# A change to a kernel

A Trainium2 kernel in raw Bass. Each change is traced through the code before it is run; then its result is given, and at the end why.

## The inputs

From the reference program:

~~~python
kernel_name = 'mk_dlrm_tower_d1_rec_r8_e8f7d6'
~~~

The reference program's inputs, by name, type and shape:

~~~text
dense_ctx: float32 [2048, 16]
ids: int32 [2048, 26]
tbl_0: float32 [1250, 32]
tbl_1: float32 [125000, 32]
tbl_2: float32 [1000, 32]
tbl_3: float32 [1250, 32]
tbl_4: float32 [1250, 32]
tbl_5: float32 [12500, 32]
tbl_6: float32 [12500, 32]
tbl_7: float32 [1250, 32]
tbl_8: float32 [125000, 32]
tbl_9: float32 [1250, 32]
tbl_10: float32 [1000, 32]
tbl_11: float32 [1250, 32]
tbl_12: float32 [12500, 32]
tbl_13: float32 [125000, 32]
tbl_14: float32 [1250, 32]
tbl_15: float32 [12500, 32]
tbl_16: float32 [1250, 32]
tbl_17: float32 [1250, 32]
tbl_18: float32 [125000, 32]
tbl_19: float32 [125000, 32]
tbl_20: float32 [1250, 32]
tbl_21: float32 [12500, 32]
tbl_22: float32 [12500, 32]
tbl_23: float32 [1250, 32]
tbl_24: float32 [1250, 32]
tbl_25: float32 [1250, 32]
W_top1: float32 [272, 512]
b_top1: float32 [512]
W_top2: float32 [512, 256]
b_top2: float32 [256]
W_top3: float32 [256, 1]
L0_rec_W1: float32 [128, 26, 26]
L0_rec_b1: float32 [128]
L0_rec_W2: float32 [128, 128, 26]
L0_rec_b2: float32 [128]
~~~

## The kernel

This version passes the check below. Parts that the changes do not touch are left out, as marked.

~~~python
from contextlib import ExitStack
import concourse.bass as bass
from concourse import mybir
P = 128
BATCH, FIELDS, DIM = 2048, 26, 32
TILES = BATCH // P
QUADS = P // DIM
DENSE, HID1, HID2 = 16, 512, 256
M1, M2 = HID1 // P, HID2 // P
HOT = [20, 23, 24, 25, 2, 10]
ORDER = [f for f in range(FIELDS) if f not in HOT] + HOT
HOTS = len(HOT)
COLD = FIELDS - HOTS
HOT_P, HOT_CHUNKS = 125, 10
HOT_CHUNKS_OF = [10, 10, 10, 10, 8, 8]
ROUNDS = [range(0, 3), range(3, 6)]
PARTS = 3
FIRST_HOT = 1
STACK = [(0, 0, 0), (DENSE, 1, 0), (2 * DENSE, 2, 0), (64, 0, 1), (64 + DENSE, 1, 1), (96, 0, 2)]
STACK_ROWS = 96 + DENSE
HALF = FIELDS // 2
K0, L0, U0, V0 = 0, 4, 8, 9
GROUP_OF = [(K0, L0), (L0, U0), (U0, V0), (V0, HALF)]
BLOCK = 32
WITHIN = sum((b - a) * (b - a + 1) // 2 for a, b in GROUP_OF)
KL, KLU = (L0 - K0) * (U0 - L0), U0 - K0
KEPT = KL + KLU
ACROSS = HALF * (HALF + 1) // 2 - WITHIN
ONE_AT, X_AT = WITHIN, BLOCK
E_AT = BLOCK + ACROSS
ROWS = [E_AT + HALF, E_AT]
BASE = [0, ROWS[0]]
PAIRS = ROWS[0] + ROWS[1]
COLS = FIELDS + 1
C_ONE, C_B = HALF, HALF + 1
AT_HALF = [0, C_B]
OWN_BLOCKS = HALF + HALF - U0
OWN_SLOTS = OWN_BLOCKS // 2
S_0, S_1, S_OWN = 0, HALF + 1, 2 * (HALF + 1)
NSLOT = S_OWN + OWN_SLOTS
SLOT_ONE = [S_0, S_1 + HALF]
TERMS_W = [(b - a) * (HALF - (b - a)) for a, b in GROUP_OF]
TERMS_X = [(U0 - L0) * (HALF - U0) + HALF - V0, (L0 - K0) * (HALF - U0) + HALF - V0, KLU * (HALF - V0), 0]
TERMS = [w + x for w, x in zip(TERMS_W, TERMS_X)]
SPEC = [TERMS[0], TERMS[1], TERMS[2] + KEPT, TERMS[3] + KEPT]
AT_OWN = [ROWS[1], ROWS[0]]
AT_FH = [c + WITHIN for c in AT_OWN]
COMMON = [c + HALF * HALF for c in AT_FH]
WPACK = [[SPEC[g] + COMMON[n] + SPEC[g + 1] for g in (0, 2)] for n in range(2)]
WPACK_AT = [[0, WPACK[0][0]], [sum(WPACK[0]), sum(WPACK[0]) + WPACK[1][0]]]
WPACK_ALL = sum(WPACK[0]) + sum(WPACK[1])
HR = DIM // 2
GR = 8
GROUPS = DIM // GR
GPH = GROUPS // 2
RW = 512 // 4
GX = [P, 2 + 2 * HALF, HALF]
GX_AT = [0, ROWS[1], ROWS[0]]
GX_FIRST = [0, GX[0], GX[0] + GX[1]]
Z1_ROWS = [ROWS[0] + GX[2], ROWS[1] + GX[1]]
RING = 5
YS = 4
CROSS = [(0, (L0, U0), (K0, L0)), (KL, (U0, V0), (K0, U0)), (KEPT, (V0, HALF), (K0, V0))]
def group(q):
    return [g for g, (a, b) in enumerate(GROUP_OF) if a <= q < b][0]
def bank_columns(n, g):
    return (SPEC[g], 0) if g % 2 == 0 else (0, COMMON[n])
def within_row(q):
    row = 0
    for a, b in GROUP_OF:
        if q < b:
            return row + (q - a) * (q - a + 1) // 2, a
        row += (b - a) * (b - a + 1) // 2
def others(g):
    a, b = GROUP_OF[g]
    cut = [(0, a, 0), (b, OWN_SLOTS, a), (max(b, OWN_SLOTS), HALF, max(b, OWN_SLOTS) - (b - a))]
    if a >= OWN_SLOTS:
        cut = [(0, a, 0)]
    return [r for r in cut if r[0] < r[1]]
def own_block(n, i):
    return i % OWN_SLOTS, 2 * n + i // OWN_SLOTS
def wait(engine, sem, count):
    if count > 0:
        engine.wait_ge(sem, count)
def build(nc, ap, tables, out):
    f32, bf16, f16, i32 = mybir.dt.float32, mybir.dt.bfloat16, mybir.dt.float16, mybir.dt.int32
    ALU, ACT = mybir.AluOpType, mybir.ActivationFunctionType
    ctx = ExitStack()
    with ctx:
        def sb(name, shape, dt=f32):
            return ctx.enter_context(nc.sbuf_tensor(name, shape, dt))
        def pb(name, shape):
            return ctx.enter_context(nc.psum_tensor(name, shape, f32))
        def sem(name):
            return ctx.enter_context(nc.semaphore(name))
        idx_all = sb("idx_all", [P, TILES, FIELDS], i32)
        gathered = sb("gathered", [P, RING, FIELDS * DIM])
        et = [sb(f"et{p}", [P, DIM, COLS]) for p in range(2)]
        bd = [sb(f"bd{p}", [P, DIM, QUADS, COLS]) for p in range(2)]
        prod = [sb(f"prod{h}", [P, HR, PAIRS]) for h in range(2)]
        tt = [sb(f"tt{p}", [P, NSLOT, P]) for p in range(2)]
        gx = [sb(f"gx{p}", [P, P]) for p in range(2)]
        cw = sb("cw", [P, 2 * HALF + OWN_SLOTS, P])
        wz1 = sb("wz1", [P, 3, P])
        z = sb("z", [P, 2, P])
        h1 = sb("h1", [P, M1, P])
# ... lines 107 to 116 left out
        ident = sb("ident", [P, P])
        hot_table = sb("hot_table", [HOT_P, HOTS, HOT_CHUNKS, PARTS, DIM], bf16)
        one_hot = sb("one_hot", [P, HOT_CHUNKS, HOTS, P], bf16)
        row_i = sb("row_i", [HOT_P, HOT_CHUNKS], i32)
        row_no = sb("row_no", [HOT_P, HOT_CHUNKS])
        ids_i = sb("ids_i", [TILES, HOTS * P], i32)
        ids_h = sb("ids_h", [TILES, HOTS * P], f16)
        ids_b = [sb(f"ids_b{p}", [HOT_P, HOTS, P + 2], f16) for p in range(2)]
        cb_own = sb("cb_own", [P, OWN_SLOTS, QUADS, BLOCK])
        uv_mem = sb("uv_mem", [P, 2 * (HALF - U0) * max(TERMS[2:])])
        oh_mem = one_hot[:, :, :, :].rearrange("p c j s -> p (c j s)").bitcast(f32)
        cb_all = oh_mem[:, 0:2 * HALF * ROWS[0]].rearrange("p (n d c) -> p n d c", n=2, d=HALF)
        cb = [cb_all[:, n, :, 0:ROWS[n]] for n in range(2)]
        cb_own_flat = cb_own[:, :, :, :].rearrange("p s i c -> p s (i c)")
        w2t = bd[1][:, :, :, :].rearrange("p r q s -> p (r q s)")[:, 0:P * FIELDS].rearrange("p (d h) -> p d h", h=P)
        wpack_all = gathered[:, 2:5, :].rearrange("p b f -> p (b f)")[:, 0:WPACK_ALL]
        wpack = [[wpack_all[:, WPACK_AT[n][i]:WPACK_AT[n][i] + WPACK[n][i]] for i in range(2)] for n in range(2)]
        tt0_mem = tt[0][:, :, :].rearrange("p s b -> p (s b)")
        wpack_t = tt0_mem[:, 0:WPACK_ALL]
        HOT_F = HOTS * HOT_CHUNKS * DIM
        hot_n = tt0_mem[0:HOT_P, WPACK_ALL:WPACK_ALL + HOT_F].rearrange("p (j c d) -> p j c d", j=HOTS, d=DIM)
        at = WPACK_ALL + HOT_F
        dense_flat = tt0_mem[:, at:at + TILES * DENSE]
        dense_n = dense_flat.rearrange("p (t f) -> p t f", f=DENSE)
        at += TILES * DENSE
        dense_part = [tt0_mem[:, at:at + TILES * DENSE].bitcast(bf16)[:, i * TILES * DENSE:(i + 1) * TILES * DENSE]
                      .rearrange("p (t f) -> p t f", f=DENSE) for i in range(2)]
        at += TILES * DENSE
        wz1_t = tt0_mem[:, at:at + 3 * P].rearrange("p (i h) -> p i h", h=P)
        assert at + 3 * P <= NSLOT * P
        wd = h1[:, :, :].rearrange("p m s -> p (m s)")[0:STACK_ROWS, :]
        dense_s = prod[1][:, :, :].rearrange("p r c -> p (r c)")[:, 0:TILES * STACK_ROWS].rearrange(
            "p (t f) -> p t f", f=STACK_ROWS)
# ... lines 150 to 155 left out
        def fold_own(x0, x1, c0, c1):
            if x0 < U0:
                return fold_kl[:, :, x0:x1, c0:c1]
            return fold_uv[:, :, x0 - U0:x1 - U0, c0:c1]
        ids_d = nc.dram_tensor("hot_ids_16", (TILES, HOTS * P), f16, kind="Internal").ap()
        ps_t = [pb(f"ps_t{n}", [P, 1024]) for n in range(2)]
# ... lines 162 to 173 left out
        cw_bank = [ps_z, ps_1, ps_2]
        s_idx, s_pack, s_w2, s_dense = sem("s_idx"), sem("s_pack"), [sem("s_w2a"), sem("s_w2b")], sem("s_dense")
        s_wz, s_hot, s_ids, s_wd, s_top = sem("s_wz"), sem("s_hot"), sem("s_ids"), sem("s_wd"), sem("s_top")
        s_ident0, s_ident, s_rows = sem("s_ident0"), sem("s_ident"), sem("s_rows")
        s_parts = sem("s_parts")
        s_ids_d = sem("s_ids_d")
        s_packed = sem("s_packed")
        s_wz_added = sem("s_wz_added")
        s_ones = sem("s_ones")
        s_prodc = sem("s_prodc")
        s_zero = sem("s_zero")
        s_own0 = sem("s_own0")
        s_dn_ps, s_dn_ev = sem("s_dn_ps"), sem("s_dn_ev")
        s_base_ps, s_base_ev = sem("s_base_ps"), sem("s_base_ev")
        s_fold = sem("s_fold")
        s_cw_ps, s_cw_ev = sem("s_cw_ps"), sem("s_cw_ev")
        s_hot_parts = sem("s_hot_parts")
        s_wparts = sem("s_wparts")
        s_b2 = sem("s_b2")
        ids_ready = [sem(f"ids_ready{p}") for p in range(2)]
        gather_done = [[sem(f"gather_done{b}{n}") for n in range(2)] for b in range(RING)]
        et_done = sem("et_done")
# ... lines 196 to 211 left out
        MOVED = 16 * (HALF + 1)
        DENSE_TURNS = [range(t, t + 4) for t in range(0, TILES, 4)]
# ... lines 214 to 216 left out
        N_PIECES = len(pieces)
        CW_TURNS = [range(*r) for r in ((0, 3), (3, 6), (6, 9), (9, 13), (13, 16), (16, 19), (19, 22), (22, 25), (25, 26),
                                        (26, 29), (29, 32), (32, 35))]
        OWN_TURN = 9
        LAST = TILES - 1
        def hot_count(t):
            return t - FIRST_HOT + 1
        def gathers_of(t, n):
            whole = HALF if n == 0 else HALF
            cold = HALF if n == 0 else HALF - HOTS
            return sum(whole if u < FIRST_HOT else cold for u in range(t % RING, t + 1, RING))
        block = ctx.enter_context(nc.Block())
        @block.sync
        def _(sp):
            sp.dma_start(idx_all[:, :, :], ap["idx"]).then_inc(s_idx, 16)
            sp.dma_start(wpack_all, ap["wa"]).then_inc(s_pack, 16)
            sp.dma_start(wpack_t, ap["wb"]).then_inc(s_pack, 16)
            for i in range(2):
                ds = slice(i * HALF, (i + 1) * HALF)
                sp.dma_start(w2t[:, ds, :], ap["w2t"][:, ds, :]).then_inc(s_w2[i], 16)
            sp.dma_start(hot_n, ap["hot"]).then_inc(s_hot, 16)
            sp.dma_start(ids_i[:, :], ap["hot_ids"]).then_inc(s_ids, 16)
            sp.dma_start(wz1[:, :, :], ap["za"]).then_inc(s_wz, 16)
            sp.dma_start(wz1_t, ap["zb"]).then_inc(s_wz, 16)
            sp.dma_start(wd, ap["wd"]).then_inc(s_wd, 16)
            sp.dma_start(small[:, :], ap["small"]).then_inc(s_top, 16)
            sp.dma_start(wt1[:, :, :], ap["wt1"]).then_inc(s_top, 16)
            sp.dma_start(wt2[:, :, :], ap["wt2"]).then_inc(s_top, 16)
            def spread_ids(t):
                for i in range(2):
                    wait(sp, one_hot_ready[i], hot_count(t - 2))
                sp.dma_start(ids_b[t % 2][:, :, 0:P], ids_d[t:t + 1, :].rearrange("a (j s) -> a j s", s=P)
                             .partition_broadcast(HOT_P).rearrange("p a j s -> p (a j) s")
                             ).then_inc(ids_ready[t % 2], 16)
            def move_gx(t):
                p, k = t % 2, t // 2
                sp.wait_ge(t_copied[0], GROUPS * (t + 1))
                wait(sp, z_done, t - 1)
                places = [gx[p], tt[p][:, SLOT_ONE[1], :], tt[p][:, SLOT_ONE[0], :]]
                for i, place in enumerate(places):
                    row, end = GX_FIRST[i], GX_FIRST[i] + GX[i]
                    while row < end:
                        d, a = row // HALF, row % HALF
                        count, at = min(HALF - a, end - row), GX_AT[i] + row - GX_FIRST[i]
                        sp.dma_start(place[at:at + count, :],
                                     tt[p][E_AT + a:E_AT + a + count, S_0 + 1 + d, :]).then_inc(gx_ready[p], 16)
                        row += count
            def store_y(t):
                sp.wait_ge(y_ready, t + 1)
                sp.dma_start(out[t * P:(t + 1) * P, :].rearrange("b a -> a b"), y[:, t % YS, :]).then_inc(s_out[t % YS], 16)
            sp.wait_ge(s_hot_parts, 1)
            sp.dma_start(ids_d, ids_h[:, :]).then_inc(s_ids_d, 16)
            sp.wait_ge(s_ids_d, 16)
            spread_ids(1)
            spread_ids(2)
            for t in range(TILES):
                if t + 3 < TILES:
                    spread_ids(t + 3)
                move_gx(t)
                if t >= 3:
                    store_y(t - 3)
            for t in range(TILES - 3, TILES):
                store_y(t)
            for i in range(YS):
                sp.wait_ge(s_out[i], 16 * (TILES // YS))
        @block.gpsimd
        def _(pool):
            nc.gpsimd.memset(ident[:, :], 0.0).then_inc(s_ident0, 1)
            pool.wait_ge(s_ident0, 1)
            nc.gpsimd.affine_select(out=ident[:, :], in_=ident[:, :], compare_op=ALU.not_equal, fill=1.0, base=0,
                                    pattern=[[-1, P]], channel_multiplier=1).then_inc(s_ident, 1)
            nc.gpsimd.iota(row_i[:, :], pattern=[[HOT_P, HOT_CHUNKS]], base=0, channel_multiplier=1
                           ).then_inc(s_rows, 1)
            pool.wait_ge(s_idx, 16)
            for t in range(TILES):
                b = t % RING
                if t == 2:
                    pool.wait_ge(s_base_ps, FIELDS)
                wait(pool, et_done, 2 * (t - RING + 1))
                for f in range(FIELDS if t < FIRST_HOT else COLD):
                    pool.indirect_dma_start(
                        out=gathered[:, b, f * DIM:(f + 1) * DIM], out_offset=None, in_=tables[f],
                        in_offset=bass.IndirectOffsetOnAxis(ap=idx_all[:, t, f:f + 1], axis=0),
                    ).then_inc(gather_done[b][f // HALF], 16)
        @block.vector
        def _(dve):
            nc.vector.memset(dense_s, 0.0).then_inc(s_parts, 1)
            for p in range(2):
                last = nc.vector.memset(et[p][:, :, C_ONE:C_ONE + 1], 1.0)
            last.then_inc(s_ones, 1)
            nc.vector.memset(cb_own[:, :, :, WITHIN:], 0.0)
            slot = own_block(0, HALF)[0]
            nc.vector.memset(cb_own[:, slot:, 1::2, KEPT:WITHIN], 0.0)
            nc.vector.memset(cb_own[:, slot:slot + V0 - U0, 1::2, KL:KEPT], 0.0).then_inc(s_own0, 1)
            dve.wait_ge(s_dense, 16)
            nc.vector.tensor_copy(dense_part[0], dense_n).then_inc(s_parts, 1)
            dve.wait_ge(s_parts, 2)
            for row, part, _ in STACK:
                if part == 0:
                    nc.vector.tensor_copy(dense_s[:, :, row:row + DENSE], dense_part[0])
            nc.vector.tensor_tensor(dense_n, dense_n, dense_part[0], ALU.subtract).then_inc(s_parts, 1)
            dve.wait_ge(s_parts, 3)
            nc.vector.tensor_copy(dense_part[1], dense_n).then_inc(s_parts, 1)
            dve.wait_ge(s_parts, 4)
            for row, part, _ in STACK:
                if part == 1:
                    nc.vector.tensor_copy(dense_s[:, :, row:row + DENSE], dense_part[1])
            nc.vector.tensor_tensor(dense_s[:, :, 2 * DENSE:3 * DENSE], dense_n, dense_part[1], ALU.subtract
                                    ).then_inc(s_parts, 1)
            dve.wait_ge(s_pack, 32)
            nc.vector.tensor_tensor(wpack_all, wpack_all, wpack_t, ALU.add).then_inc(s_packed, 1)
            dve.wait_ge(s_ids, 16)
            nc.vector.tensor_copy(ids_h[:, :], ids_i[:, :]).then_inc(s_hot_parts, 1)
            dve.wait_ge(s_rows, 1)
            nc.vector.tensor_copy(row_no[:, :], row_i[:, :]).then_inc(s_hot_parts, 1)
            dve.wait_ge(s_hot, 16)
            for i in range(PARTS):
                nc.vector.tensor_copy(hot_table[:, :, :, i, :], hot_n).then_inc(s_hot_parts, 1)
                dve.wait_ge(s_hot_parts, 2 * i + 3)
                if i < PARTS - 1:
                    nc.vector.tensor_tensor(hot_n, hot_n, hot_table[:, :, :, i, :], ALU.subtract).then_inc(s_hot_parts, 1)
                    dve.wait_ge(s_hot_parts, 2 * i + 4)
            HOT_PARTS_DONE = 2 + 2 * PARTS - 1
            dve.wait_ge(s_wz, 32)
            nc.vector.tensor_tensor(wz1[:, :, :], wz1[:, :, :], wz1_t, ALU.add).then_inc(s_wz_added, 1)
            dve.wait_ge(s_dn_ps, len(DENSE_TURNS))
            for h in range(2):
                for n in range(2):
                    at = BASE[n] + ONE_AT
                    last = nc.vector.memset(prod[h][:, :, at:at + 1], 1.0)
            last.then_inc(s_prodc, 1)
            def fold(second):
                for q in range(HALF):
                    row, p0 = within_row(q)
                    count = q - p0 + 1 - second
                    if count:
                        o = cb_all[:, :, :, row:row + count]
                        if second:
                            term = fold_half[:, :, q, p0:q, :].rearrange("p n y d -> p n d y")
                        else:
                            term = fold_half[:, :, p0:q + 1, q, :].rearrange("p n x d -> p n d x")
                        nc.vector.tensor_tensor(o, o, term, ALU.add)
                for row, (q0, q1), (p0, p1) in CROSS:
                    for n in range(2):
                        o = cb[n][:, :, X_AT + row:X_AT + row + (q1 - q0) * (p1 - p0)].rearrange(
                            "p d (y x) -> p d y x", x=p1 - p0)
                        if second:
                            term = fold_half[:, n, q0:q1, p0:p1, :].rearrange("p x y d -> p d x y")
                        else:
                            term = fold_half[:, n, p0:p1, q0:q1, :].rearrange("p x y d -> p d y x")
                        last = nc.vector.tensor_tensor(o, o, term, ALU.add)
                last.then_inc(s_fold, 1)
            def fold_kept(second):
                for q in range(HALF):
                    row, p0 = within_row(q)
                    g, count = group(q), q - p0 + 1 - second
                    if not count:
                        continue
                    size = GROUP_OF[g][1] - p0
                    fo = fold_own(p0, p0 + size, 0, TERMS_W[g]).rearrange("p n x (y d) -> p n x y d", y=size)
                    if second:
                        term = fo[:, :, q - p0, 0:q - p0, :].rearrange("p n y d -> p n d y")
                    else:
                        term = fo[:, :, 0:q - p0 + 1, q - p0, :].rearrange("p n x d -> p n d x")
                    for d0, d1, place in others(g):
                        slot, i = own_block(0, d0)
                        o = cb_own[:, slot:slot + d1 - d0, i::2, row:row + count].rearrange("p s n c -> p n s c")
                        nc.vector.tensor_tensor(o, o, term[:, :, place:place + d1 - d0, :], ALU.add)
                xs, ys = (GROUP_OF[1], GROUP_OF[0]) if second else (GROUP_OF[0], GROUP_OF[1])
                at = TERMS_W[int(second)]
                slot = own_block(0, HALF)[0]
                for n in range(2):
                    term = fold_own(*xs, at, at + (ys[1] - ys[0]) * (HALF - U0))[:, n, :, :].rearrange(
                        "p x (y d) -> p x y d", d=HALF - U0).rearrange(
                            "p x y d -> p d x y" if second else "p x y d -> p d y x")
                    o = cb_own[:, slot:, own_block(n, HALF)[1], 0:KL].rearrange("p d (y x) -> p d y x", x=L0 - K0)
                    nc.vector.tensor_tensor(o, o, term, ALU.add)
                if second:
                    term = fold_own(U0, V0, TERMS_W[2], TERMS[2]).rearrange("p n x (y d) -> p n (x d) y", d=HALF - V0)
                else:
                    term = fold_own(K0, U0, TERMS[0] - (HALF - V0), TERMS[0]).rearrange("p n x d -> p n d x")
                o = cb_own[:, slot + V0 - U0:, 1::2, KL:KEPT].rearrange("p s n c -> p n s c")
                last = nc.vector.tensor_tensor(o, o, term, ALU.add)
                last.then_inc(s_fold, 1)
            def one_hots(t, i):
                if i == 0:
                    dve.wait_ge(ids_ready[t % 2], 16 * len(range(2 - t % 2, t + 1, 2)))
                wait(dve, rows_picked[i], hot_count(t - 1))
                fields = ROUNDS[i]
                js = slice(fields[0], fields[-1] + 1)
                for c in range(HOT_CHUNKS):
                    last = nc.vector.tensor_scalar(one_hot[0:HOT_P, c, js, :], ids_b[t % 2][:, js, 0:P],
                                                   row_no[:, c:c + 1], None, ALU.is_equal)
                last.then_inc(one_hot_ready[i], 1)
            def place_rows(t, i):
                dve.wait_ge(rows_picked[i], hot_count(t))
                fields = ROUNDS[i]
                nf = len(fields)
                f0 = (COLD + fields[0]) * DIM
                nc.vector.tensor_reduce(gathered[:, t % RING, f0:f0 + nf * DIM].rearrange("p (f k) -> p f k", k=DIM),
                                        ps_s[:, 0:nf * PARTS * DIM].rearrange("s (f i d) -> s f d i", i=PARTS, d=DIM),
                                        axis=mybir.AxisListType.X, op=ALU.add).then_inc(rows_placed[i], 1)
            def transposed(t, n):
                p, b = t % 2, t % RING
                wait(dve, bd_ready, t - 1)
                if n == 1:
                    for i in range(2):
                        wait(dve, rows_placed[i], hot_count(t))
                dve.wait_ge(gather_done[b][n], 16 * gathers_of(t, n))
                nc.vector.transpose(
                    et[p][:, :, AT_HALF[n]:AT_HALF[n] + HALF].rearrange("p r f -> p f r"),
                    gathered[:, b, n * HALF * DIM:(n + 1) * HALF * DIM].rearrange("p (f k) -> p f k", k=DIM)
                ).then_inc(et_done, 1)
            def products(t, h, n):
                e = et[t % 2][:, h * HR:(h + 1) * HR, :]
                dve.wait_ge(et_done, 2 * t + n + 1)
                if n == 0:
                    wait(dve, t_done[1], GROUPS * (t - 1) + GPH * (h + 1))
                    nc.vector.tensor_copy(prod[h][:, :, E_AT:E_AT + HALF], e[:, :, 0:HALF])
                f0 = AT_HALF[n]
                def within(q):
                    row, p0 = within_row(q)
                    at, count = BASE[n] + row, q - p0 + 1
                    return nc.vector.tensor_tensor(
                        prod[h][:, :, at:at + count], e[:, :, f0 + p0:f0 + q + 1],
                        e[:, :, f0 + q:f0 + q + 1].broadcast_to([P, HR, count]), ALU.mult)
                def across(row, q0, q1, p0, p1):
                    at, ny, nx = BASE[n] + X_AT + row, q1 - q0, p1 - p0
                    nc.vector.tensor_tensor(
                        prod[h][:, :, at:at + ny * nx].rearrange("p r (y x) -> p r y x", x=nx),
                        e[:, :, f0 + p0:f0 + p1].unsqueeze(2).broadcast_to([P, HR, ny, nx]),
                        e[:, :, f0 + q0:f0 + q1].unsqueeze(3).broadcast_to([P, HR, ny, nx]), ALU.mult)
                (kl, ql, pl), (klu, qu, pu), (all_, qv, pv) = CROSS
                v1 = (qv[0] + qv[1]) // 2
                long_at = {3: (all_, qv[0], v1, *pv), 6: (kl, *ql, *pl),
                           9: (all_ + (v1 - qv[0]) * (pv[1] - pv[0]), v1, qv[1], *pv), 11: (klu, *qu, *pu)}
                for q in range(HALF):
                    last = within(q)
                    if q in long_at:
                        across(*long_at[q])
                if n == 1:
                    last.then_inc(prod_ready[h], 1)
            transposed(0, 0)
            dve.wait_ge(s_prodc, 1)
            dve.wait_ge(s_ones, 1)
            for h in range(2):
                products(0, h, 0)
            dve.wait_ge(s_base_ev, FIELDS)
            dve.wait_ge(s_own0, 1)
            fold(0)
            transposed(0, 1)
            for h in range(2):
                products(0, h, 1)
            dve.wait_ge(s_fold, 1)
            fold(1)
            dve.wait_ge(s_fold, 2)
            fold_kept(0)
            dve.wait_ge(s_fold, 3)
            fold_kept(1)
            lower, last_part = slice(64, STACK_ROWS), slice(96, STACK_ROWS)
            dve.wait_ge(s_wd, 16)
            nc.vector.tensor_copy(wt1d[0:64, :], wd[0:64])
            for i, (rows, left) in enumerate(((lower, lower), (lower, last_part))):
                nc.vector.tensor_copy(wt1d[rows, :], wd[rows]).then_inc(s_wparts, 1)
                dve.wait_ge(s_wparts, 2 * i + 1)
                nc.vector.tensor_tensor(wd[left], wd[left], wt1d[left, :], ALU.subtract).then_inc(s_wparts, 1)
                dve.wait_ge(s_wparts, 2 * i + 2)
            nc.vector.tensor_copy(wt1d[last_part, :], wd[last_part]).then_inc(s_wparts, 1)
            dve.wait_ge(s_cw_ps, len(CW_TURNS))
            for i in range(2):
                one_hots(1, i)
                place_rows(1, i)
            for s in range(TILES):
                if s >= 1:
                    for n in range(2):
                        products(s, 1, n)
                hot = s + 2 < TILES
                if hot:
                    one_hots(s + 2, 0)
                    one_hots(s + 2, 1)
                if s + 1 < TILES:
                    for n in range(2):
                        transposed(s + 1, n)
                if hot:
                    place_rows(s + 2, 0)
                if s + 1 < TILES:
                    for n in range(2):
                        products(s + 1, 0, n)
                if hot:
                    place_rows(s + 2, 1)
        @block.scalar
        def _(act):
            act.dma_start(dense_n, ap["dense"]).then_inc(s_dense, 16)
            def copy(dst, src):
                return nc.scalar.activation(dst, src, ACT.Copy)
            def zero(p):
                return nc.scalar.activation(bd[p][:, :, :, :].rearrange("p r q s -> p r (q s)"),
                                            ident[:, 0:QUADS * COLS].unsqueeze(1).broadcast_to([P, DIM, QUADS * COLS]),
                                            ACT.Copy, scale=0.0)
            act.wait_ge(s_ident, 1)
            zero(0).then_inc(s_zero, 1)
            for i, ts in enumerate(DENSE_TURNS):
                act.wait_ge(s_dn_ps, i + 1)
                copy(dense_t[:, ts[0] * P:(ts[-1] + 1) * P],
                     dense_bank[i][0:STACK_ROWS, 0:len(ts) * P]).then_inc(s_dn_ev, 1)
            act.wait_ge(s_own0, 1)
            for x in range(FIELDS):
                n, q = x // HALF, x % HALF
# ... lines 525 to 527 left out
                copy(cb[1 - n][:, q, :], bank[:, common:common + ROWS[1 - n]])
                slot, i = own_block(n, q)
                copy(cb_own[:, slot, i, 0:WITHIN], bank[:, common + AT_OWN[n]:common + AT_FH[n]])
                copy(fold_half[:, n, q, :, :].rearrange("p y d -> p (y d)"),
                     bank[:, common + AT_FH[n]:common + COMMON[n]])
                if g >= 2:
                    kept = KL if g == 2 else KEPT
                    at = spec + TERMS[g]
                    slot, i = own_block(n, HALF + q - U0)
                    copy(cb_own[:, slot, i, 0:kept], bank[:, at:at + kept])
                copy(fold_own(q, q + 1, 0, TERMS[g])[:, n, :, :].rearrange("p x c -> p (x c)"),
                     bank[:, spec:spec + TERMS[g]]).then_inc(s_base_ev, 1)
# ... lines 540 to 543 left out
            def diagonal(t, q):
                p = t % 2
                rows = slice(q * DIM, (q + 1) * DIM)
                if q == 0:
                    wait(act, t_done[1], GROUPS * (t - 1))
                    act.wait_ge(et_done, 2 * t + 2)
                    act.wait_ge(s_zero, min(t + 1, 2))
                last = copy(bd[p][rows, :, q, :], et[p][rows, :, :])
                if q == QUADS - 1:
                    last.then_inc(bd_ready, 1)
            def triples_out(t, g, n):
# ... lines 555 to 560 left out
                left = HALF - OWN_SLOTS
                parts = [(0, ROWS[n], 0, (S_0, S_1)[n], (C_ONE, 0)[n], HALF + 1),
                         (0, BLOCK, low, S_OWN, c, OWN_SLOTS),
                         (0, BLOCK, high, S_OWN, c + OWN_SLOTS, left),
                         (X_AT, BLOCK, high, S_OWN + left, c + U0, HALF - U0)]
                for row, rows, at, s0, c0, count in parts:
                    last = copy(
                        tt[p][at:at + rows, s0:s0 + count, :].rearrange("p s (q r) -> p s q r", q=QUADS)[:, :, :, samples],
                        ps_t[n][row:row + rows, :].rearrange("p (r w) -> p r w", w=RW)[:, :, 0:QUADS * COLS].rearrange(
                            "p r (q s) -> p s q r", q=QUADS)[:, c0:c0 + count, :, :])
                last.then_inc(t_copied[n], 1)
            def z_out(t):
                act.wait_ge(z_done, t + 1)
                wait(act, top1_done, t)
                copy(z[:, 0, :], z1_ps)
                if t == 0:
                    act.wait_ge(s_b2, 1)
                nc.scalar.activation(z[:, 1, :], z2_ps, ACT.Identity, bias=b2k[:, 0:1]).then_inc(z_ready, 1)
            def h1_out(t):
                act.wait_ge(top1_done, t + 1)
                wait(act, top2_done, t)
                if t == 0:
                    act.wait_ge(s_wparts, 5)
                for m in range(M1):
                    last = nc.scalar.activation(h1[:, m, :], ps_1[:, m * P:(m + 1) * P], ACT.Relu,
                                                bias=bt1[:, m:m + 1])
                last.then_inc(h1_ready, 1)
            def h2_out(t):
                act.wait_ge(top2_done, t + 1)
                wait(act, y_done, t)
                for m in range(M2):
                    last = nc.scalar.activation(h2[:, m, :], ps_2[:, m * P:(m + 1) * P], ACT.Relu,
                                                bias=bt2[:, m:m + 1])
                last.then_inc(h2_ready, 1)
            def y_out(t):
                act.wait_ge(y_done, t + 1)
                wait(act, s_out[t % YS], 16 * (t // YS))
                copy(y[:, t % YS, :], last_y_ps if t == LAST else y_ps).then_inc(y_ready, 1)
# ... lines 599 to 659 left out
        def _(pe):
            pe.wait_ge(s_ident, 1)
            pe.wait_ge(s_parts, 5)
            for i, ts in enumerate(DENSE_TURNS):
                for j, t in enumerate(ts):
                    last = nc.tensor.transpose(dense_bank[i][0:STACK_ROWS, j * P:(j + 1) * P], dense_s[:, t, :],
                                               ident[:, :])
                last.then_inc(s_dn_ps, 1)
            pe.wait_ge(s_packed, 1)
            for x in range(FIELDS):
                n, g = x // HALF, group(x % HALF)
# ... lines 671 to 680 left out
            def triples(t, g, n):
                p, h = t % 2, g // GPH
                if g % GPH == 0 and n == 0:
                    if h == 0:
                        pe.wait_ge(bd_ready, t + 1)
                    pe.wait_ge(prod_ready[h], t + 1)
                wait(pe, t_copied[n], GROUPS * t + g)
                for j in range(GR):
                    r = g * GR + j
                    last = nc.tensor.matmul(
                        ps_t[n][0:ROWS[n], j * RW:j * RW + QUADS * COLS],
                        prod[h][:, r - h * HR, BASE[n]:BASE[n] + ROWS[n]],
                        bd[p][:, r, :, :].rearrange("p q s -> p (q s)"), start=True, stop=True)
                last.then_inc(t_done[n], 1)
            def pick_rows(t, i):
                pe.wait_ge(one_hot_ready[i], hot_count(t))
                wait(pe, rows_placed[1 - i], hot_count(t) - (1 - i))
                for jj, j in enumerate(ROUNDS[i]):
                    chunks = HOT_CHUNKS_OF[j]
                    for c in range(chunks):
                        last = nc.tensor.matmul(ps_s[:, jj * PARTS * DIM:(jj + 1) * PARTS * DIM],
                                                one_hot[0:HOT_P, c, j, :],
                                                hot_table[:, j, c, :, :].rearrange("p i d -> p (i d)"),
                                                start=(c == 0), stop=(c == chunks - 1))
                last.then_inc(rows_picked[i], 1)
            def z2_part(t, lo, hi):
                p = t % 2
                if lo == 0:
                    for n in range(2):
                        pe.wait_ge(t_copied[n], GROUPS * (t + 1))
                    wait(pe, z_ready, t)
                for i in range(lo, hi):
                    _, _, rows, s = pieces[i]
                    nc.tensor.matmul(z2_ps, cw[0:rows, i, :], tt[p][0:rows, s, :],
                                     start=(i == 0), stop=(i == N_PIECES - 1))
            def z1_part(t):
                p = t % 2
                if t == 0:
                    pe.wait_ge(s_wz_added, 1)
                pe.wait_ge(gx_ready[p], MOVED * (t // 2 + 1))
                nc.tensor.matmul(z1_ps, wz1[:, 2, :], gx[p][:, :], start=True, stop=False)
                for n in range(2):
                    last = nc.tensor.matmul(z1_ps, wz1[0:Z1_ROWS[n], n, :], tt[p][0:Z1_ROWS[n], SLOT_ONE[n], :],
                                            start=False, stop=(n == 1))
                last.then_inc(z_done, 1)
            def top1(t):
                if t == 0:
                    pe.wait_ge(s_wparts, 5)
                    pe.wait_ge(s_top, 16 * 3)
                pe.wait_ge(z_ready, t + 1)
                wait(pe, h1_ready, t)
                for m in range(M1):
                    cols = slice(m * P, (m + 1) * P)
                    nc.tensor.matmul(ps_1[:, cols], wt1d[:, cols], dense_t[:, t * P:(t + 1) * P],
                                     start=True, stop=False)
                    nc.tensor.matmul(ps_1[:, cols], wt1[:, 0, cols], z[:, 0, :], start=False, stop=False)
                    last = nc.tensor.matmul(ps_1[:, cols], wt1[:, 1, cols], z[:, 1, :], start=False, stop=True)
                last.then_inc(top1_done, 1)
            def top2(t):
                pe.wait_ge(h1_ready, t + 1)
                wait(pe, h2_ready, t)
                wait(pe, y_ready, t)
                for m in range(M2):
                    for c in range(M1):
                        last = nc.tensor.matmul(ps_2[:, m * P:(m + 1) * P], wt2[:, c, m * P:(m + 1) * P], h1[:, c, :],
                                                start=(c == 0), stop=(c == M1 - 1))
                last.then_inc(top2_done, 1)
            def top3(t):
                pe.wait_ge(h2_ready, t + 1)
                for c in range(M2):
                    last = nc.tensor.matmul(y_ps, wt3[:, c:c + 1], h2[:, c, :], start=(c == 0), stop=(c == M2 - 1))
                last.then_inc(y_done, 1)
            pe.wait_ge(s_prodc, 1)
            for g in range(GROUPS):
                for n in range(2):
                    triples(0, g, n)
            for i, turn_pieces in enumerate(CW_TURNS):
                pe.wait_ge(s_fold, 2 if i < OWN_TURN else 4)
                wait(pe, s_cw_ev, i - 2)
                bank = cw_bank[i % 3]
                for j, c in enumerate(turn_pieces):
                    src, d, rows, _ = pieces[c]
                    last = nc.tensor.transpose(bank[0:rows, j * P:(j + 1) * P], src[:, d, :], ident[:, :])
                last.then_inc(s_cw_ps, 1)
            pe.wait_ge(s_hot_parts, 7)
            for i in range(2):
                pick_rows(1, i)
            for i in range(2):
                pick_rows(2, i)
            pe.wait_ge(s_cw_ev, len(CW_TURNS))
            for s in range(1, TILES):
                hot = s + 2 < TILES
                triples(s, 0, 0)
                triples(s, 0, 1)
                if s >= 2:
                    top1(s - 2)
                z2_part(s - 1, 0, 4)
                triples(s, 1, 0)
                z2_part(s - 1, 4, 12)
                triples(s, 1, 1)
                z2_part(s - 1, 12, 18)
                triples(s, 2, 0)
                if s >= 2:
                    top2(s - 2)
                if hot:
                    pick_rows(s + 2, 0)
                triples(s, 2, 1)
                z2_part(s - 1, 18, 26)
                if s >= 2:
                    top3(s - 2)
                triples(s, 3, 0)
                if hot:
                    pick_rows(s + 2, 1)
                triples(s, 3, 1)
                z2_part(s - 1, 26, N_PIECES)
                z1_part(s - 1)
            z2_part(LAST, 0, 4)
            top1(LAST - 1)
# ... lines 799 to 804 left out
            for m in range(M1):
                nc.tensor.matmul(last1_ps[m], wt1d[:, m * P:(m + 1) * P], dense_t[:, LAST * P:],
                                 start=True, stop=False)
            pe.wait_ge(z_ready, TILES)
            for m in range(M1):
                cols = slice(m * P, (m + 1) * P)
# ... lines 811 to 829 left out
TABLES = [f"tbl_{f}" for f in ORDER]
ONE, ZERO = FIELDS * FIELDS, FIELDS * FIELDS + 1
def packed_terms():
# ... lines 833 to 835 left out
    for n in range(2):
        f0 = n * HALF
        for q in range(HALF):
            row, p0 = within_row(q)
            at = BASE[n] + row
            w1z[at:at + q - p0 + 1] = w1q[f0 + q, f0 + p0:f0 + q + 1]
        for row, (q0, q1), (p0, p1) in CROSS:
            at = BASE[n] + X_AT + row
            w1z[at:at + (q1 - q0) * (p1 - p0)] = w1q[f0 + q0:f0 + q1, f0 + p0:f0 + p1].reshape(-1)
    w1z[ONE_AT] = ONE
    w1x = w1q[HALF:, 0:HALF].reshape(-1)
    z_rows = np.full((3, P), ZERO)
    for n in range(2):
        first = GX_FIRST[2 - n]
        z_rows[n, 0:ROWS[n]] = w1z[BASE[n]:BASE[n] + ROWS[n]]
        z_rows[n, ROWS[n]:Z1_ROWS[n]] = w1x[first:first + GX[2 - n]]
    z_rows[2, 0:GX[0]] = w1x[0:GX[0]]
    w1p = w1z.copy()
    w1p[BASE[1] + ONE_AT] = ONE
    packs = [[np.full(WPACK[n][i], ZERO) for i in range(2)] for n in range(2)]
    for n in range(2):
        own, other = (slice(m * HALF, (m + 1) * HALF) for m in (n, 1 - n))
        f0 = n * HALF
        def terms(w, at, ys, ds, width=None, place=0):
            (y0, y1), (d0, d1) = ys, ds
            width = width or d1 - d0
            w[at:at + (y1 - y0) * width].reshape(y1 - y0, width)[:, place:place + d1 - d0] = \
                w1q[f0 + y0:f0 + y1, f0 + d0:f0 + d1]
            return at + (y1 - y0) * width
        for g, (a, b) in enumerate(GROUP_OF):
# ... lines 866 to 869 left out
            if g < 2:
                at = terms(w, at, GROUP_OF[1 - g], (U0, HALF))
                at = terms(w, at, (U0, V0), (V0, HALF))
            elif g == 2:
                at = terms(w, at, (K0, U0), (V0, HALF))
            if g >= 2:
                x = BASE[n] + X_AT
                w[at:at + KEPT] = w1z[x:x + KEPT]
        for i in range(2):
            w = packs[n][i][SPEC[2 * i]:SPEC[2 * i] + COMMON[n]]
            w[AT_OWN[n]:AT_FH[n]] = w1z[BASE[n]:BASE[n] + WITHIN]
            w[AT_FH[n]:COMMON[n]] = w1q[own, other].reshape(-1)
            w[0:ROWS[1 - n]] = w1p[BASE[1 - n]:BASE[1 - n] + ROWS[1 - n]]
    return np.concatenate([packs[n][i] for n in range(2) for i in range(2)]), z_rows
def laid_out(inputs):
# ... lines 885 to 891 left out
    def second(codes):
        single = (codes >= ONE) | (codes % (FIELDS + 1) == 0)
        return np.where(single, ZERO, codes)
# ... lines 895 to 905 left out
    hot = np.zeros((HOT_P, HOTS, HOT_CHUNKS, DIM), np.float32)
# ... lines 907 to 911 left out
    for row, _, _ in STACK:
# ... lines 913 to 918 left out
def kernel(**inputs):
# ... lines 920 to 925 left out
    for name, a in laid_out({k: np.asarray(v) for k, v in inputs.items()}).items():
        arrays[f"in_{name}"] = a
        ap[name] = nc.dram_tensor(f"in_{name}", a.shape, mybir.dt.from_np(a.dtype), kind="ExternalInput").ap()
    out = nc.dram_tensor("out", (BATCH, 1), mybir.dt.float32, kind="ExternalOutput").ap()
# ... lines 930 to 933 left out
~~~

## The check

Each version is built for the chip and then run in the instruction-level simulator with its race detector on. The run must end, and the outputs must be finite and agree with the reference within bounds. A version can fail by a data race, a semaphore race, a deadlock, NaN or inf, wrong values, a read of memory that it has not written, or a refusal by the build. The simulator fills memory that was never written with NaN and refuses most reads of bytes that still belong to an earlier tile.

## Change 1, to the kernel above

~~~diff
--- before.py
+++ after.py
@@ -15,7 +15,7 @@
 HOT_CHUNKS_OF = [10, 10, 10, 10, 8, 8]
 ROUNDS = [range(0, 3), range(3, 6)]
 PARTS = 3
-FIRST_HOT = 1
+FIRST_HOT = 2
 STACK = [(0, 0, 0), (DENSE, 1, 0), (2 * DENSE, 2, 0), (64, 0, 1), (64 + DENSE, 1, 1), (96, 0, 2)]
 STACK_ROWS = 96 + DENSE
 HALF = FIELDS // 2
@@ -267,7 +267,6 @@
             sp.wait_ge(s_hot_parts, 1)
             sp.dma_start(ids_d, ids_h[:, :]).then_inc(s_ids_d, 16)
             sp.wait_ge(s_ids_d, 16)
-            spread_ids(1)
             spread_ids(2)
             for t in range(TILES):
                 if t + 3 < TILES:
@@ -300,51 +299,6 @@
                     ).then_inc(gather_done[b][f // HALF], 16)
         @block.vector
         def _(dve):
-            nc.vector.memset(dense_s, 0.0).then_inc(s_parts, 1)
-            for p in range(2):
-                last = nc.vector.memset(et[p][:, :, C_ONE:C_ONE + 1], 1.0)
-            last.then_inc(s_ones, 1)
-            nc.vector.memset(cb_own[:, :, :, WITHIN:], 0.0)
-            slot = own_block(0, HALF)[0]
-            nc.vector.memset(cb_own[:, slot:, 1::2, KEPT:WITHIN], 0.0)
-            nc.vector.memset(cb_own[:, slot:slot + V0 - U0, 1::2, KL:KEPT], 0.0).then_inc(s_own0, 1)
-            dve.wait_ge(s_dense, 16)
-            nc.vector.tensor_copy(dense_part[0], dense_n).then_inc(s_parts, 1)
-            dve.wait_ge(s_parts, 2)
-            for row, part, _ in STACK:
-                if part == 0:
-                    nc.vector.tensor_copy(dense_s[:, :, row:row + DENSE], dense_part[0])
-            nc.vector.tensor_tensor(dense_n, dense_n, dense_part[0], ALU.subtract).then_inc(s_parts, 1)
-            dve.wait_ge(s_parts, 3)
-            nc.vector.tensor_copy(dense_part[1], dense_n).then_inc(s_parts, 1)
-            dve.wait_ge(s_parts, 4)
-            for row, part, _ in STACK:
-                if part == 1:
-                    nc.vector.tensor_copy(dense_s[:, :, row:row + DENSE], dense_part[1])
-            nc.vector.tensor_tensor(dense_s[:, :, 2 * DENSE:3 * DENSE], dense_n, dense_part[1], ALU.subtract
-                                    ).then_inc(s_parts, 1)
-            dve.wait_ge(s_pack, 32)
-            nc.vector.tensor_tensor(wpack_all, wpack_all, wpack_t, ALU.add).then_inc(s_packed, 1)
-            dve.wait_ge(s_ids, 16)
-            nc.vector.tensor_copy(ids_h[:, :], ids_i[:, :]).then_inc(s_hot_parts, 1)
-            dve.wait_ge(s_rows, 1)
-            nc.vector.tensor_copy(row_no[:, :], row_i[:, :]).then_inc(s_hot_parts, 1)
-            dve.wait_ge(s_hot, 16)
-            for i in range(PARTS):
-                nc.vector.tensor_copy(hot_table[:, :, :, i, :], hot_n).then_inc(s_hot_parts, 1)
-                dve.wait_ge(s_hot_parts, 2 * i + 3)
-                if i < PARTS - 1:
-                    nc.vector.tensor_tensor(hot_n, hot_n, hot_table[:, :, :, i, :], ALU.subtract).then_inc(s_hot_parts, 1)
-                    dve.wait_ge(s_hot_parts, 2 * i + 4)
-            HOT_PARTS_DONE = 2 + 2 * PARTS - 1
-            dve.wait_ge(s_wz, 32)
-            nc.vector.tensor_tensor(wz1[:, :, :], wz1[:, :, :], wz1_t, ALU.add).then_inc(s_wz_added, 1)
-            dve.wait_ge(s_dn_ps, len(DENSE_TURNS))
-            for h in range(2):
-                for n in range(2):
-                    at = BASE[n] + ONE_AT
-                    last = nc.vector.memset(prod[h][:, :, at:at + 1], 1.0)
-            last.then_inc(s_prodc, 1)
             def fold(second):
                 for q in range(HALF):
                     row, p0 = within_row(q)
@@ -400,7 +354,7 @@
                 last.then_inc(s_fold, 1)
             def one_hots(t, i):
                 if i == 0:
-                    dve.wait_ge(ids_ready[t % 2], 16 * len(range(2 - t % 2, t + 1, 2)))
+                    dve.wait_ge(ids_ready[t % 2], 16 * len(range(FIRST_HOT + (t - FIRST_HOT) % 2, t + 1, 2)))
                 wait(dve, rows_picked[i], hot_count(t - 1))
                 fields = ROUNDS[i]
                 js = slice(fields[0], fields[-1] + 1)
@@ -456,11 +410,56 @@
                         across(*long_at[q])
                 if n == 1:
                     last.then_inc(prod_ready[h], 1)
+            nc.vector.memset(dense_s, 0.0).then_inc(s_parts, 1)
+            for p in range(2):
+                last = nc.vector.memset(et[p][:, :, C_ONE:C_ONE + 1], 1.0)
+            last.then_inc(s_ones, 1)
+            nc.vector.memset(cb_own[:, :, :, WITHIN:], 0.0)
+            slot = own_block(0, HALF)[0]
+            nc.vector.memset(cb_own[:, slot:, 1::2, KEPT:WITHIN], 0.0)
+            nc.vector.memset(cb_own[:, slot:slot + V0 - U0, 1::2, KL:KEPT], 0.0).then_inc(s_own0, 1)
+            dve.wait_ge(s_dense, 16)
+            nc.vector.tensor_copy(dense_part[0], dense_n).then_inc(s_parts, 1)
+            dve.wait_ge(s_parts, 2)
+            for row, part, _ in STACK:
+                if part == 0:
+                    nc.vector.tensor_copy(dense_s[:, :, row:row + DENSE], dense_part[0])
+            nc.vector.tensor_tensor(dense_n, dense_n, dense_part[0], ALU.subtract).then_inc(s_parts, 1)
+            dve.wait_ge(s_parts, 3)
+            nc.vector.tensor_copy(dense_part[1], dense_n).then_inc(s_parts, 1)
+            dve.wait_ge(s_parts, 4)
+            for row, part, _ in STACK:
+                if part == 1:
+                    nc.vector.tensor_copy(dense_s[:, :, row:row + DENSE], dense_part[1])
+            nc.vector.tensor_tensor(dense_s[:, :, 2 * DENSE:3 * DENSE], dense_n, dense_part[1], ALU.subtract
+                                    ).then_inc(s_parts, 1)
+            dve.wait_ge(s_pack, 32)
+            nc.vector.tensor_tensor(wpack_all, wpack_all, wpack_t, ALU.add).then_inc(s_packed, 1)
             transposed(0, 0)
+            dve.wait_ge(s_dn_ps, len(DENSE_TURNS))
+            for h in range(2):
+                for n in range(2):
+                    at = BASE[n] + ONE_AT
+                    last = nc.vector.memset(prod[h][:, :, at:at + 1], 1.0)
+            last.then_inc(s_prodc, 1)
             dve.wait_ge(s_prodc, 1)
             dve.wait_ge(s_ones, 1)
             for h in range(2):
                 products(0, h, 0)
+            dve.wait_ge(s_ids, 16)
+            nc.vector.tensor_copy(ids_h[:, :], ids_i[:, :]).then_inc(s_hot_parts, 1)
+            dve.wait_ge(s_rows, 1)
+            nc.vector.tensor_copy(row_no[:, :], row_i[:, :]).then_inc(s_hot_parts, 1)
+            dve.wait_ge(s_hot, 16)
+            for i in range(PARTS):
+                nc.vector.tensor_copy(hot_table[:, :, :, i, :], hot_n).then_inc(s_hot_parts, 1)
+                dve.wait_ge(s_hot_parts, 2 * i + 3)
+                if i < PARTS - 1:
+                    nc.vector.tensor_tensor(hot_n, hot_n, hot_table[:, :, :, i, :], ALU.subtract).then_inc(s_hot_parts, 1)
+                    dve.wait_ge(s_hot_parts, 2 * i + 4)
+            HOT_PARTS_DONE = 2 + 2 * PARTS - 1
+            dve.wait_ge(s_wz, 32)
+            nc.vector.tensor_tensor(wz1[:, :, :], wz1[:, :, :], wz1_t, ALU.add).then_inc(s_wz_added, 1)
             dve.wait_ge(s_base_ev, FIELDS)
             dve.wait_ge(s_own0, 1)
             fold(0)
@@ -473,6 +472,8 @@
             fold_kept(0)
             dve.wait_ge(s_fold, 3)
             fold_kept(1)
+            transposed(1, 0)
+            products(1, 0, 0)
             lower, last_part = slice(64, STACK_ROWS), slice(96, STACK_ROWS)
             dve.wait_ge(s_wd, 16)
             nc.vector.tensor_copy(wt1d[0:64, :], wd[0:64])
@@ -482,18 +483,24 @@
                 nc.vector.tensor_tensor(wd[left], wd[left], wt1d[left, :], ALU.subtract).then_inc(s_wparts, 1)
                 dve.wait_ge(s_wparts, 2 * i + 2)
             nc.vector.tensor_copy(wt1d[last_part, :], wd[last_part]).then_inc(s_wparts, 1)
+            transposed(1, 1)
+            products(1, 0, 1)
+            for n in range(2):
+                products(1, 1, n)
             dve.wait_ge(s_cw_ps, len(CW_TURNS))
             for i in range(2):
-                one_hots(1, i)
-                place_rows(1, i)
-            for s in range(TILES):
-                if s >= 1:
+                one_hots(2, i)
+            for i in range(2):
+                place_rows(2, i)
+                one_hots(3, i)
+            for s in range(1, TILES):
+                hot = s + 2 < TILES
+                if s >= 2:
                     for n in range(2):
                         products(s, 1, n)
-                hot = s + 2 < TILES
-                if hot:
-                    one_hots(s + 2, 0)
-                    one_hots(s + 2, 1)
+                    if hot:
+                        one_hots(s + 2, 0)
+                        one_hots(s + 2, 1)
                 if s + 1 < TILES:
                     for n in range(2):
                         transposed(s + 1, n)
@@ -763,10 +770,6 @@
                     last = nc.tensor.transpose(bank[0:rows, j * P:(j + 1) * P], src[:, d, :], ident[:, :])
                 last.then_inc(s_cw_ps, 1)
             pe.wait_ge(s_hot_parts, 7)
-            for i in range(2):
-                pick_rows(1, i)
-            for i in range(2):
-                pick_rows(2, i)
             pe.wait_ge(s_cw_ev, len(CW_TURNS))
             for s in range(1, TILES):
                 hot = s + 2 < TILES
@@ -776,7 +779,11 @@
                     top1(s - 2)
                 z2_part(s - 1, 0, 4)
                 triples(s, 1, 0)
+                if s == 1:
+                    pick_rows(2, 0)
                 z2_part(s - 1, 4, 12)
+                if s == 1:
+                    pick_rows(2, 1)
                 triples(s, 1, 1)
                 z2_part(s - 1, 12, 18)
                 triples(s, 2, 0)
~~~

### Trace

1. The hunks in order.
 - `FIRST_HOT` 1→2: alters `hot_count`, `gathers_of` and the Pool gather range.
 - Sync: `spread_ids(1)` goes (`ids_b[1]`, `ids_ready[1]`).
 - Vector: the setup block moves below the helper definitions.
 - `one_hots`: new `ids_ready` count.
 - Setup re-sequenced: `transposed(0, 0)` ahead of the `s_dn_ps` wait; the `ids_h`, `row_no`, `hot_table` and `wz1` work after `products(0, h, 0)`.
 - New early `transposed(1, n)` and `products(1, h, n)` (`et[1]`, `prod`, `et_done`, `prod_ready`) around the `wt1d` split.
 - Vector loop starts at `s=1`, preceded by one-hots for tiles 2 and 3.
 - PE: the early `pick_rows(1)` and `pick_rows(2)` go; `pick_rows(2, i)` appears inside `s == 1` (`ps_s`).

2. Gathers. Tiles 0 and 1 now gather 26 fields, later tiles 20. `gathers_of(1,1)` is 13, so the wait is 208. Tile 6, same slot 1, gives 13+7=20, or 320; Pool issues exactly 13 and then 7 in half 1. Tile 2 gives 7, tile 5 gives 13+7. Does anything need placed rows for tile 1? `transposed(1,1)` waits for `rows_placed` only if `hot_count(1)`=0 is positive, so no wait, and the hot columns come from the gather. `idx_all` has all 26 columns for every tile; `laid_out` is partly left out, so its fill for tile 1 is not visible.

3. Slots 2 to 4 of `gathered` hold `wpack_all`. Tile 1's extra gathers land in slot 1, so the Pool guard at `t == 2` (`s_base_ps`) is still at the first overlapping tile. `place_rows(2, i)` writes slot 2 after `dve.wait_ge(s_base_ev, FIELDS)` in Vector order. Closed.

4. Ids. `spread_ids(t)` waits `one_hot_ready` ≥ t−3: none for 2 and 3 (first use of each buffer), 1 for tile 4, which is exactly tile 2's one-hots. `ids_ready` counts: t=2 gives `range(2,3,2)`, 16; t=3 gives `range(3,4,2)`, 16; t=4 gives 32; t=15 gives seven, 112, against spreads 3,5,…,15, seven. No second spread of a parity is in flight before the first is consumed, so each count is met by its own increments.

5. Is `tt[0]`, which holds `hot_n`, `dense_n` and `wz1_t`, overwritten while the delayed splits read it? Sizes: `WPACK_ALL` 1690, hot 1920, so `wz1_t` ends at 4506 of 4736. The writer is `triples_out(0, …)`, whose source needs PE's `triples(0)`. That waits `prod_ready[0]` ≥ 1, incremented only by `products(0, 0, 1)`, which follows the splits and the `wz1` add on the Vector queue. `s_prodc` no longer carries that order, but `prod_ready` does. `move_gx(0)` needs `t_copied`, later still.

6. `fold_half` and `fold_kl` placement is in left-out lines. Could `fold_half` share `tt[0]`? ScalarE's base copies fill it after `s_packed`, which preceded the hot splits before the change too, and `fold(1)` runs after `products(0, 1, 1)`, when `tt[0]` may be receiving triples. So that placement does not fit the passing order. The new tile-1 writes come after `fold_kept(1)` in any case.

7. `dense_s` lies in `prod[1]`. `transposed(0, 0)` writes only `et[0]`; the prod memsets and products still come after `dve.wait_ge(s_dn_ps, …)`. Can the early transpose stall the dense work? It waits only on gathers fed by `s_idx`, and all `s_parts` and `s_packed` increments are issued before it. No cycle.

8. `s_hot_parts` keeps its order: ids 1, rows 2, then 3 to 7. Sync's wait at 1, the Vector waits 3,4,5,6,7 and PE's 7 all match. The Sync block at 1 merely ends later; `products(0, h, 0)`, now ahead of it, needs nothing from Sync beyond the loads already queued.

9. Early tile 1. `transposed(1, 0)` makes `et_done` 3, and `products(1,0,0)` waits for 3; `products(1, 0, 1)` waits for 4. The write of `prod[0]` waits `t_done[1]` ≥ 2, the write of `prod[1]` ≥ 4. The Trainium skill's TensorE page says matmuls complete in program order, so half 0's reads of those groups have ended as well. Could that wait be circular? PE issues all of `triples(0)` before the CW turns and needs only `s_prodc` 1, `prod_ready` 1, `bd_ready` 1 and ScalarE copies. The CW turns need `s_fold` 4, already issued earlier on the Vector queue. ScalarE's main order is left out, but `et_done` 4 now comes sooner than before, so none of its waits is delayed by this.

10. Start of the hot pipeline. Vector: wait `s_cw_ps` 12 (this protects `cb_all` inside `one_hot`), `one_hots(2,0)`, `one_hots(2,1)`, `place_rows(2,0)`, `one_hots(3,0)`, `place_rows(2,1)`, `one_hots(3,1)`. PE at s=1: `triples(1,0,·)` and `triples(1,1,0)` need `prod_ready[0]` 2, issued before. `pick_rows(2,0)` waits `one_hot_ready[0]` 1; `pick_rows(2,1)` waits `one_hot_ready[1]` 1 and `rows_placed[0]` 1, both available. `one_hots(3,0)` waits `rows_picked[0]` 1, so `one_hot` is not overwritten while read. `pick_rows(3,0)` waits `one_hot_ready[0]` 2 and `rows_placed[1]` 1. The single `ps_s` buffer alternates write and read throughout.

11. Does a pick inside the open `z2_ps` accumulation matter? `pick_rows(s + 2, 0)` already sits between z2 pieces 18 and 26 unclosed, with its own `start` flag, and only pieces 4 and 12 are added points. The same tensors are involved, so bank sharing would already clear the sum there.

12. Vector s=1: products of half 1 are skipped, having been done early; `transposed(2, n)` waits `bd_ready` 1 and `rows_placed` 1; `place_rows(3,0)` waits picks that PE issues after `triples(1,2,0)` (`prod_ready[1]` 2, done); `products(2,0,·)` waits `t_done[1]` 6; `place_rows(3,1)` waits `pick_rows(3,1)`, after `triples(1,3,0)`. s=2: `products(2,1,·)` at 8, then `one_hots(4,·)`. s=14 has `hot` false; s=15 does only `products(15,1,·)`. Each tile and half appears once.

13. Sync at t=1 waits `one_hot_ready` 1 before `move_gx(1)`; at t=2 it waits 2 (tile 3's one-hots). Neither depends on a later `gx`: PE first needs `gx_ready[0]` at the end of s=1, sent before both.

14. Weighing: no fault found. The riskiest access is the delayed read of `hot_n` and `wz1_t` in `tt[0]`, closed by `pe.wait_ge(prod_ready[h], t + 1)`. What remains open is ScalarE's left-out order and the input layout. The forecast is a pass.

Verdict before the run: it passes the check (chance of passing: 88 in 100).

### Result

The version passed the check. It also gave the right result on a Trainium2 chip.

## Why change 1 passed

A near version deadlocked:

~~~text
DeadlockException: Deadlock detected!
simulate(): machine quiescent with 5 timeline(s) still parked — deadlock:
  Core 0: DVE waits for SP, SP waits for ACT, ACT waits for DVE.
  Core 0: DVE is stuck at I-1743 (EventSemaphore, just before kernel.py:362): ids_ready1 (Sem132) is 16 and must be >= 32. SP I-105 (DMACopy, kernel.py:248) would add 16, but comes 15 instructions after I-89, where SP is stuck; 5 more instructions would add to it.
  Core 0: SP is stuck at I-89 (DMACopy, kernel.py:261): t_copied0 (Sem155) is 6 and must be >= 8. ACT I-3534 (Activation, kernel.py:518) would add 1, but comes 10 instructions after I-3522, where ACT is stuck; 57 more instructions would add to it.
[cut]
~~~

From that version to this one:

~~~diff
--- before.py
+++ after.py
@@ -355,5 +355,5 @@
             def one_hots(t, i):
                 if i == 0:
-                    dve.wait_ge(ids_ready[t % 2], 16 * len(range(2 - t % 2, t + 1, 2)))
+                    dve.wait_ge(ids_ready[t % 2], 16 * len(range(FIRST_HOT + (t - FIRST_HOT) % 2, t + 1, 2)))
                 wait(dve, rows_picked[i], hot_count(t - 1))
                 fields = ROUNDS[i]
~~~

The place most easily broken is the count that `one_hots` waits for on `ids_ready`. With `FIRST_HOT = 2` the change deletes `spread_ids(1)`, so by `one_hots(3, i)` only `spread_ids(3)` has raised `ids_ready[1]`, to 16. The changed line counts `range(FIRST_HOT + (t - FIRST_HOT) % 2, t + 1, 2)`, which for t=3 is `range(3, 4, 2)`: one spread, 16.

The near version kept `range(2 - t % 2, t + 1, 2)`, which for t=3 is `range(1, 4, 2)`: two spreads, 32. Its message says so: `ids_ready1` "is 16 and must be >= 32". The next increment, SP I-105, would be `spread_ids(5)`; the five later ones are tiles 7 to 15. SP never reaches it because it is parked at `t_copied0` 6 of 8, the wait in `move_gx(1)`. ACT waits for DVE, likely in `diagonal(2, 0)` for `et_done` 6, since `transposed(2, n)` follows `one_hots(3, i)` on DVE. Even tiles were unharmed: both formulas start at 2.

The rule comes from the code and the message: a wait may count only increments that can be issued before it. In the passing original `spread_ids(1)` gave the first of the two increments.

The trace in hindsight. The forecast was right. Step 4 decided it: counts of 16, 16, 32 and, at t=15, 112 all match the spreads issued, and it is the very line the near version lacks.

Step 9's "none of its waits is delayed" does not follow from `et_done` alone: the increments for ScalarE's `act.wait_ge(s_wparts, 5)` now come behind `transposed(1, 0)` and `products(1, 0, 0)`. That wait is still met on arrival, because it follows `top1_done` 1, and `top1(0)` on PE waits for the same count. Step 11's "between z2 pieces 18 and 26" is false: `pick_rows(s + 2, 0)` comes after piece 17 and before piece 18.

Step 6 rested on left-out placements of `fold_half` and `fold_kl`, and step 9 on ScalarE's left-out order; step 2 left `laid_out` open. The passing run, and the chip's right result, settle these doubts for this version.

To carry over. When a change drops the first use of a double-buffered semaphore, recount every wait that sums its increments from the new first trip, for each parity, and check that the next increment is not queued behind that wait.
